# A change to a kernel

A Trainium2 kernel in raw Bass. Each change is traced through the code before it is run; then its result is given, and at the end why.

## The inputs

The reference program's inputs, by name, type and shape:

~~~text
x: float32 [1354, 256]
adj: float32 [1354, 1354]
L0_gnn_Wq: float32 [256, 256]
L0_gnn_bq: float32 [256]
L0_gnn_Wk: float32 [256, 256]
L0_gnn_bk: float32 [256]
L0_gnn_Wv: float32 [256, 256]
L0_gnn_bv: float32 [256]
L1_gnn_W_sa: float32 [256, 256]
L1_gnn_a_sa: float32 [1, 512]
L1_gnn_W_gcnb: float32 [256, 256]
L1_gnn_b_gcnb: float32 [256]
L1_gnn_Wa: float32 [1, 512]
L1_gnn_ba: float32 [1]
L1_gnn_Wb: float32 [1, 512]
L1_gnn_bb: float32 [1]
L2_gnn_W: float32 [256, 256]
L2_gnn_b: float32 [256]
L3_gnn_W: float32 [256, 256]
L3_gnn_U: float32 [256, 256]
~~~

## The kernel

This version passes the check below. Parts that the changes do not touch are left out, as marked.

~~~python
from contextlib import ExitStack
import concourse.bass as bass
from concourse import mybir
ALU = mybir.AluOpType
ACT = mybir.ActivationFunctionType
AX_X = mybir.AxisListType.X
F32 = mybir.dt.float32
F32R = mybir.dt.float32r
BF16 = mybir.dt.bfloat16
P = 128
N = 1354
D = 256
C = D // P
NB = -(-N // P)
LAST = N - (NB - 1) * P
W = D + 2
WA = D + 4
# ... lines 18 to 24 stand in the diff
SLOTS = 15
SLOTS3 = 18
LAG3 = 15
RING = 3
RAMPS = 8
# ... lines 30 to 33 left out
TINY = 2.0 ** -60
# ... lines 35 to 40 stand in the diff
    return blocks(g)[-1] + 1
def summed2(n):
    return SUMS2.index(n) + 1
# ... lines 44 to 53 left out
def item_bank(kind, b):
    return ITEM_BANKS[ITEMS.index((kind, b))]
class Banks:
    def __init__(self, scores, shifts, moved, values, sums):
        self.scores, self.shifts, self.moved, self.values, self.sums = scores, shifts, moved, values, sums
B0 = Banks([0, 1], [2, 3], [7, 3], [6, 5], [4, 5, 6, 7])
B3 = Banks([4, 5], [6, 7], [6, 7], [1, 2], [0, 1, 2, 3])
# ... lines 61 to 63 left out
TOTALS_BANK, COPY_BANK = 2, 3
OWN_W = [2 * NB - 1] + [n for n in range(2 * NB, NT) if n % 3 != 2]
XB_BANKS, XA_BANKS = [4, 5, 6, 7], [0, 1, 2, 3]
Y_BANKS = [[4, 5], [6, 7], [2, 3]]
# ... lines 68 to 76 left out
def graph_layers_kernel(nc, x, adjT, wq, wk, wvT, wsa, wgcn, w2, w3, w3T, u3T, asa, cols, rws, eye, out):
    with ExitStack() as ctx:
        def sb(name, shape, dt=F32, home=ctx):
            return home.enter_context(nc.sbuf_tensor(name, shape, dt))
        def sem(name):
            return ctx.enter_context(nc.semaphore(name))
        def sems(name, n):
            return [sem(f"{name}{k}") for k in range(n)]
        def f(ap):
            return ap.bitcast(F32)
        x_sb = sb("x_sb", [P, NB, D])
        adjT_sb = sb("adjT_sb", [P, NB, N])
        big_hi, big_lo = sb("big_hi", [P, NB * W], F32R), sb("big_lo", [P, NB * W], F32R)
# ... lines 90 to 92 left out
        h_mid = sb("h_mid", [P, NB, C, P])
        with ExitStack() as early:
            p_hi, p_lo = sb("p_hi", [P, RING, BANK], F32R, early), sb("p_lo", [P, RING, BANK], F32R, early)
        more = sb("more", [P, 2 * RING, BANK])
        v_hi, v_lo = sb("v_hi", [P, NB, W], F32R), sb("v_lo", [P, NB, W], F32R)
# ... lines 98 to 102 left out
        s_sb = sb("s_sb", [P, SLOTS, BANK])
        with ExitStack() as early:
            m_masks = sb("m_masks", [P, 2, BANK], F32R, early)
        m_sb = sb("m_sb", [P, 2, BANK])
# ... lines 107 to 113 left out
        raw_a, raw_b = sb("raw_a", [P, C, WA]), sb("raw_b", [P, C, W])
# ... lines 115 to 117 left out
        w_lo = sb("w_lo", [P, RING, BANK], F32R)
        rows_sb = sb("rows_sb", [P, 3 * D + 2])
        cols_sb = sb("cols_sb", [P, 6, C])
        ident = sb("ident", [P, P])
        z_buf = sb("z_buf", [P, 4, D])
# ... lines 123 to 130 left out
        tail_lo = sb("tail_lo", [P, 1, W], F32R)
# ... lines 132 to 135 left out
        sx = sb("sx", [P, NB, 4])
        minus_r, e_left = sb("minus_r", [P, NB]), sb("e_left", [P, NB])
# ... lines 138 to 142 left out
        sal = sb("sal", [P, NB])
# ... lines 144 to 151 stand in the diff
        def staged(k):
            return s_sb[:, k, :].rearrange("p (c n) -> p c n", c=C)
        totals = [t[:, :, :].rearrange("p c n -> p (c n)")[:, 0:BANK] for t in (raw_a, raw_b)]
        w_full = [t.rearrange("p b d -> p (b d)") for t in (z_buf[:, 0:2, :], z_buf[:, 2:4, :], asa_sb[:, :, :])]
# ... lines 156 to 158 left out
        left = s_sb[:, 0:3, :]
        t2 = s_sb[:, 3:7, :].rearrange("p (u h) (b d) -> p u (h b) d", u=2, d=D)
        w2_hi, w2_lo = [w_lo[:, k, :].rearrange("p (c n) -> p c n", c=C) for k in (2, 1)]
# ... lines 162 to 190 stand in the diff
            elif n < 4:
                t = m_masks[:, n - 2, :]
            elif n == 4:
                t = spare_mask
            elif n < 8:
                t = mid_hi[:, (n - 5) * BANK:(n - 4) * BANK]
            elif n < 10:
                t = s_masks[:, n - 1, :]
            elif n < 13:
                k = (0, 1280, 2304)[n - 10]
                t = mid_lo[:, k:k + BANK]
            elif n < 19 or n == NT - 1:
                t = (p_hi if n < 16 or n == NT - 1 else p_lo)[:, (n - 13) % RING if n < 19 else 0, :]
            elif n < 25:
                t = s_masks[:, n - 10, :]
            else:
                t = s_masks[:, n - 25, :]
            return t[0:rows(n % NB), 0:CW[n // NB]]
        def y_part(t, gi, m):
            return t[:, m, gi * BANK:gi * BANK + CW[gi]]
        def out2_part(b):
            return ps[0:rows(b), P2_BANKS[b], 0:D]
# ... lines 213 to 219 stand in the diff
        def turned(b, layer):
            return ps[:, TURNED[layer][b], 0:D].rearrange("p (c n) -> p c n", c=C)
# ... lines 222 to 227 left out
        wsa_in, wg_in, w2_in, w3_in, asa_in = (sem(n) for n in ("wsa_in", "wg_in", "w2_in", "w3_in", "asa_in"))
        x_in, a_in = sems("x_in", NG), sems("a_in", 6)
        out_sent, pads_set, prep_v = sem("out_sent"), sem("pads_set"), sem("prep_v")
# ... lines 231 to 235 left out
        zd, zt, hhi, hlo, h_set = (sem(n) for n in ("zd", "zt", "hhi", "hlo", "h_set"))
        x_add = sems("x_add", 4)
        t_mm, t_hi, t_lo = sems("t_mm", 2), sems("t_hi", 2), sems("t_lo", 2)
        v_mm, vhi, vlo = sems("v_mm", 2), sems("vhi", 2), sem("vlo")
        s_mm, s_add, s_max, s_sub = sems("s_mm", 2), sems("s_add", 2), sems("s_max", 2), sems("s_sub", 2)
        mt_mm, mx_red, mx_sum, mx_set, mb_mm = (sems("mt_mm", 2), sems("mx_red", 2), sem("mx_sum"), sems("mx_set", 2),
                                                sems("mb_mm", 2))
        phi, pf, plo, agg = sem("phi"), sems("pf", 2), sem("plo"), sems("agg", 2)
# ... lines 244 to 246 left out
        g_mm, ghi, glo, h_mm, h1hi, h1lo, sx_set = (
            sem(n) for n in ("g_mm", "ghi", "glo", "h_mm", "h1hi", "h1lo", "sx_set"))
        left_mm, left_set, row_hi, row_lo = (sem(n) for n in ("left_mm", "left_set", "row_hi", "row_lo"))
        right_set, el_set, el_eps = sem("right_set"), sem("el_set"), sem("el_eps")
        ahi, alo, alo_odd, xb_mm, xa_mm = sem("ahi"), sem("alo"), sem("alo_odd"), sem("xb_mm"), sem("xa_mm")
        masked, ramp_done, e_hi, e_f, e_lo = (sem(n) for n in ("masked", "ramp_done", "e_hi", "e_f", "e_lo"))
        zz_set, zz_max, t2_set, ez_set, ral_set, t2_scaled = (
            sem(n) for n in ("zz_set", "zz_max", "t2_set", "ez_set", "ral_set", "t2_scaled"))
        share_step, joined, th_set = (sem(n) for n in ("share_step", "joined", "th_set"))
# ... lines 256 to 262 stand in the diff
            if value > 0:
                eng.wait_ge(s, value)
# ... lines 265 to 274 left out
        def products(eng, out_ap, lhs, rhs, first, last):
            eng.matmul(out_ap, lhs[0], rhs[0], start=first, stop=False)
            eng.matmul(out_ap, lhs[0], rhs[1], start=False, stop=False)
            return eng.matmul(out_ap, lhs[1], rhs[0], start=False, stop=last)
        block = ctx.enter_context(nc.Block())
        @block.sync
        def _(sp):
            def weight(dst, src, signal):
                sp.dma_start(dst, src.rearrange("(c p) n -> p c n", p=P)).then_inc(signal, 16)
# ... lines 284 to 308 left out
            weight(w3T_sb[:, :, :], w3T, lw_in)
# ... lines 310 to 344 stand in the diff
            sp.wait_ge(out_sent, 16 * NB)
        @block.gpsimd
        def _(pool):
            pool.memset(x_sb[64:P, NB - 1, :], 0.0).then_inc(pads_set, 1)
# ... lines 349 to 354 stand in the diff
                ins = pool.tensor_tensor(mr_all[:, b0:b1, 1], mr_all[:, b0:b1, 1], mhalf[:, 0:1].broadcast_to((P, b1 - b0)),
# ... lines 356 to 388 left out
            def sides(gi):
# ... lines 390 to 393 left out
                pool.tensor_scalar(e_left[:, b0:b1], e_left[:, b0:b1], EPS, None, ALU.mult).then_inc(el_eps, 1)
            def adj_lo(n):
                pool.wait_ge(ahi, n + 1)
# ... lines 397 to 403 stand in the diff
            sides(1)
# ... lines 405 to 415 left out
            def plus_eye(b):
                r, n = rows(b), (b // PER) * NB + b
# ... lines 418 to 423 stand in the diff
                plus_eye(b)
# ... lines 425 to 431 left out
            def add_total(n):
                gi, j = n // NB, n % NB
                pool.wait_ge(pf[1], n + 1)
                r = totals[gi % 2][0:rows(j), 0:CW[gi]]
                if j == 1:
                    wait(pool, tot_mm, gi - 1)
# ... lines 438 to 444 stand in the diff
                add_total(n)
        @block.scalar
        def _(act):
            def split(k, dst, src, scale=1.0):
                act.activation(dst, src, ACT.Copy, scale=scale).then_inc(whi[k], 1)
            def z(b, layer):
                act.wait_ge(ln, NG * layer + b // PER + 1)
                wait(act, zt, turns_before(layer) + b - 3)
                act.activation(z_buf[:, b % 4, :], x_sb[:, b, :], ACT.Identity, bias=mr_all[:, b, 0:1],
                               scale=mr_all[:, b, 1:2]).then_inc(zd, 1)
            def h_full(b):
# ... lines 456 to 462 stand in the diff
                act.activation(z_buf[:, b % 4, :], x_sb[:, b, :], ACT.Identity, bias=mr_all[:, b, 0:1],
                               scale=mr_all[:, b, 1:2]).then_inc(zd, 1)
            def h2_hi(b):
                r = rows(b)
                act.wait_ge(xb_mm, NT)
                act.wait_ge(ln, NG * 2 + b // PER + 1)
                act.activation(g[0][0:r, b, 0:D], x_sb[0:r, b, :], ACT.Relu, bias=mr_all[0:r, b, 0:1],
# ... lines 470 to 476 stand in the diff
                    dst = tT[0][:, m, gi * BANK:gi * BANK + CW[gi]]
# ... lines 478 to 482 left out
            def values(b, a):
# ... lines 484 to 488 left out
                if a == 0:
                    act.activation(r_all[0:rows(b), b:b + 1], ps[0:rows(b), bank, D:D + 1], ACT.Identity,
                                   bias=bqc[0:rows(b), 0:1]).then_inc(r_set, 1)
                act.activation(dst, ps[0:rows(b), bank, 0:D], ACT.Copy).then_inc(vhi[a], 1)
            def exps(n):
# ... lines 494 to 499 stand in the diff
                    act.wait_ge(wext_set, 1)
                    for part in a_in:
# ... lines 502 to 505 left out
                act.activation(signs(k), adjT_sb[0:rows(k), k, :], ACT.Sign).then_inc(nz_set, 1)
            def degree(k):
                act.wait_ge(nz_set, k + 1)
# ... lines 509 to 526 stand in the diff
                act.wait_ge(left_mm, gi + 1)
                act.wait_ge(plo, 2 * SLOTS + gi + 1)
                bank = item_bank("left", gi)
# ... lines 530 to 596 left out
            def adj_hi(n):
# ... lines 598 to 612 stand in the diff
                    if gi == 2:
                        act.wait_ge(x_add[1], b % PER + 1)
                    act.activation(t2[0:rows(b), gi % 2, b % PER, :], ps[0:rows(b), XB_BANKS[b % PER], 0:D],
# ... lines 616 to 729 left out
            def exp3(n):
                act.wait_ge(s_sub[1], n + 1)
                act.activation(slot3(n), slot3(n), ACT.Exp, scale=-1.0 / TINY).then_inc(pf[1], 1)
            def w_hi(n):
                w_done(act, n)
# ... lines 735 to 741 stand in the diff
# ... lines 742 to 754 left out
        def _(dve):
# ... lines 756 to 767 left out
            def aggr(b, layer):
                dve.wait_ge(st, NB * layer + b + 1)
                dve.bn_aggr(mr_all[:, b, :], x_stats[:, b, :]).then_inc(mv, 1)
                if b + 1 == last_of(b // PER):
                    g0 = b // PER * PER
                    dve.wait_ge(mv, NB * layer + b + 1)
                    dve.tensor_scalar(mr_all[:, g0:b + 1, 0], mr_all[:, g0:b + 1, 0], -1.0, None, ALU.mult)
                    dve.tensor_scalar(mr_all[:, g0:b + 1, 1], mr_all[:, g0:b + 1, 1], EPS, None, ALU.add).then_inc(veps, 1)
# ... lines 776 to 782 stand in the diff
                    bank = (T3_BANKS[gi] if a else B0.moved)[m]
                    at_ = slice(gi * BANK, gi * BANK + CW[gi])
# ... lines 785 to 797 left out
            def add(n):
# ... lines 799 to 801 left out
# ... lines 802 to 808 stand in the diff
                bank = (B3 if a else B0).shifts[gi % 2]
# ... lines 810 to 820 left out
            def running(n, a, op):
                gi, j = n // NB, n % NB
# ... lines 823 to 831 stand in the diff
# ... lines 832 to 842 left out
            def shift(n, a):
                gi, j = n // NB, n % NB
# ... lines 845 to 855 stand in the diff
                b0, b1 = blocks(gi)[0], last_of(gi)
                banks = slice(B0.sums[0], B0.sums[0] + b1 - b0)
                dve.reciprocal(rinv[:, b0:b1], ps[:, banks, D]).then_inc(rinv_set[0], 1)
                for b in blocks(gi):
                    r, bank = rows(b), B0.sums[b % PER]
                    dve.wait_ge(rinv_set[0], gi + 1)
                    dve.scalar_tensor_tensor(out=x_sb[0:r, b, :], in0=ps[0:r, bank, 0:D], scalar=rinv[0:r, b:b + 1],
# ... lines 863 to 874 stand in the diff
                dve.tensor_tensor(v_lo[0:r, b, 0:D], ps[0:r, bank, 0:D], f(v_hi[0:r, b, 0:D]),
                                  ALU.subtract).then_inc(h1lo, 1)
# ... lines 877 to 992 left out
            def adj_lo(n):
                dve.wait_ge(ahi, n + 1)
# ... lines 995 to 1001 stand in the diff
                    dve.wait_ge(plo, NT)
                dve.tensor_scalar(sum1(n), adj_tile(n), 0.0, FAR, ALU.is_equal, ALU.mult).then_inc(masked, 1)
            def ramp(n):
                gi, j = n // NB, n % NB
# ... lines 1006 to 1017 stand in the diff
                dve.wait_ge(xb_mm, NB * (gi + 1))
                dve.wait_ge(sx_set, b1)
# ... lines 1020 to 1050 left out
            def mask_2(n):
# ... lines 1052 to 1055 left out
                elif 5 <= n < 13:
                    dve.wait_ge(xb_mm, NT)
                elif 13 <= n < 19:
# ... lines 1059 to 1065 stand in the diff
                    dve.wait_ge(ln, NG * 3)
                    dve.tensor_scalar(z_buf[:, b % 4, :], x_sb[:, b, :], mr_all[:, b, 1:2], mr_all[:, b, 0:1], ALU.mult,
# ... lines 1068 to 1217 left out
            def add3(n):
                gi, j = n // NB, n % NB
# ... lines 1220 to 1226 stand in the diff
                    wait(dve, tot_add, 10 * (k // NB) + max(k % NB, 1))
                if gi and j == 0:
# ... lines 1229 to 1235 stand in the diff
                dve.wait_ge(phi, NT + n - 2)
                dve.wait_ge(w_copied, n - 2)
                dve.tensor_tensor(full3(n), slot3(n), adj_tile(n), ALU.mult).then_inc(w_own, 1)
            def weights3_lo(n):
# ... lines 1240 to 1246 stand in the diff
                dve.wait_ge(vhi[1], b + 1)
                dve.tensor_tensor(g[1][0:r, b, 0:D], ps[0:r, bank, 0:D], f(g[0][0:r, b, 0:D]), ALU.subtract).then_inc(vlo, 1)
# ... lines 1249 to 1318 left out
        def _(pe):
            def turn(b, layer):
                pe.wait_ge(zd, NB * layer + b + 1)
                if turned_before(b, layer):
# ... lines 1323 to 1328 stand in the diff
                    for c in range(C):
# ... lines 1330 to 1344 left out
                return ins
# ... lines 1346 to 1357 stand in the diff
                bank = (B3 if a else B0).values[b % 2]
# ... lines 1359 to 1383 left out
            def score(n, a):
                gi, j = n // NB, n % NB
                banks, layer = (B3, 3) if a else (B0, 0)
# ... lines 1387 to 1398 stand in the diff
            def turn_max(gi, a):
                bank = (B3 if a else B0).shifts[gi % 2]
# ... lines 1401 to 1407 left out
            def spread_max(gi, a):
                bank = (B3 if a else B0).shifts[gi % 2]
                pe.wait_ge(mx_set[a], gi + 1)
                for b in blocks(gi):
                    k = b % PER
# ... lines 1413 to 1421 stand in the diff
                    mine = slice((b % PER) * P, (b % PER) * P + rows(b))
                    out_ap = ps[0:rows(b), banks[b % PER], 0:cols_]
                    pe.matmul(out_ap, left_[0][0:k, n % RING, mine], right_[0][0:k, j, 0:cols_], start=(j == 0), stop=False)
                    pe.matmul(out_ap, left_[0][0:k, n % RING, mine], right_[1][0:k, j, 0:cols_], start=False, stop=False)
                before_lo()
                for b in blocks(gi):
                    mine = slice((b % PER) * P, (b % PER) * P + rows(b))
# ... lines 1429 to 1444 stand in the diff
                pe.wait_ge(phi, n + 1)
                if n == 0:
                    h_done(pe, 0, NB)
                    pe.wait_ge(vlo, NB)
# ... lines 1449 to 1456 stand in the diff
                             x_add[0]).then_inc(agg[0], 1)
# ... lines 1458 to 1513 left out
            def project_g(b):
                h_done(pe, 1, b + 1)
# ... lines 1516 to 1528 stand in the diff
                for b in blocks(gi):
# ... lines 1530 to 1566 left out
            def aggregate_b(n):
# ... lines 1568 to 1570 left out
                if n == 0:
                    pe.wait_ge(h1lo, 6)
# ... lines 1573 to 1585 stand in the diff
                pe.wait_ge(h1lo, n % NB + 1)
                if n == 0:
# ... lines 1588 to 1597 stand in the diff
                             joined).then_inc(xa_mm, 1)
# ... lines 1599 to 1691 left out
# ... lines 1692 to 1697 stand in the diff
                    pe.wait_ge(t_lo[1], 2 * NG)
                    h_done(pe, 3, NB)
# ... lines 1700 to 1718 stand in the diff
                if n < NT - 1:
                    ins.then_inc(agg[1], 1)
# ... lines 1721 to 1768 left out
def kernel(**inputs):
# ... lines 1770 to 1773 left out
# ... lines 1774 to 1780 stand in the diff
        "wsa": a["L1_gnn_W_sa"], "wgcn": a["L1_gnn_W_gcnb"], "w2": a["L2_gnn_W"],
        "w3": a["L3_gnn_W"], "w3T": a["L3_gnn_W"].T, "u3T": a["L3_gnn_U"].T,
# ... lines 1783 to 1798 left out
~~~

## The check

Each version is built for the chip and then run in the instruction-level simulator with its race detector on. The run must end, and the outputs must be finite and agree with the reference within bounds. A version can fail by a data race, a semaphore race, a deadlock, NaN or inf, wrong values, a read of memory that it has not written, or a refusal by the build. The simulator fills memory that was never written with NaN and refuses most reads of bytes that still belong to an earlier tile.

## Change 1, to the kernel above

~~~diff
--- before.py
+++ after.py
@@ -18,7 +18,11 @@
 BANK = 512
 PER = BANK // P
 NG = -(-NB // PER)
-REST, REST_B = 3 * LAST - P, 3 * (LAST + 1) - P
+TWICE = 52
+ONCE = LAST - TWICE
+KEYS = LAST + TWICE
+SHIFTED = slice(96, 96 + ONCE)
+DOUBLED = [("0", 10), ("0", 21), ("0", 32), ("b", 10), ("a", 10), ("b", 21), ("a", 21), ("b", 32)] + [("3", n) for n in ()]
 NT = NG * NB
 CW = [min(BANK, N - g * BANK) for g in range(NG)]
 LAG = 15
@@ -35,6 +39,10 @@
 HALF_SCALE = 0.5 * D ** -0.5
 def rows(b):
     return LAST if b == NB - 1 else P
+def keys(b):
+    return KEYS if b == NB - 1 else P
+def doubled(kind, n):
+    return DOUBLED.index((kind, n)) + 1
 def blocks(g):
     return range(g * PER, min((g + 1) * PER, NB))
 def last_of(g):
@@ -144,8 +152,8 @@
         deg = sb("deg", [P, NB])
         rdeg = sb("rdeg", [P, NB])
         rb = sb("rb", [P, NB])
-        hT0 = [t[:, 0:C * N].rearrange("p (c n) -> p c n", c=C) for t in (big_hi, big_lo)]
-        hT3 = [t[:, :, :].rearrange("p b w -> p (b w)")[:, 0:C * N].rearrange("p (c n) -> p c n", c=C) for t in (v_hi, v_lo)]
+        hT0 = [t[:, 0:C * (N + TWICE)].rearrange("p (c n) -> p c n", c=C) for t in (big_hi, big_lo)]
+        hT3 = [t[:, :, :].rearrange("p b w -> p (b w)")[:, 0:C * (N + TWICE)].rearrange("p (c n) -> p c n", c=C) for t in (v_hi, v_lo)]
         g = [t[:, :].rearrange("p (b w) -> p b w", w=W) for t in (big_hi, big_lo)]
         tT = [t[:, 0:C * N].rearrange("p (c n) -> p c n", c=C) for t in (mid_hi, mid_lo)]
         at = [t[:, 0:RING * BANK].rearrange("p (r n) -> p r n", r=RING) for t in (mid_hi, mid_lo)]
@@ -162,29 +170,29 @@
         bv_row, b2_row, g_row = rows_sb[:, 0:D], rows_sb[:, D:2 * D], rows_sb[:, 2 * D:]
         bq_col, bk_col = cols_sb[:, 0, :], cols_sb[:, 1, :]
         def slot(n):
-            return s_sb[0:rows(n % NB), n % SLOTS, 0:CW[n // NB]]
+            return s_sb[0:keys(n % NB), n % SLOTS, 0:CW[n // NB]]
         def slot3(n):
             k = n % SLOTS3
-            return (s_sb[:, k, :] if k < SLOTS else more[:, k - SLOTS, :])[0:rows(n % NB), 0:CW[n // NB]]
+            return (s_sb[:, k, :] if k < SLOTS else more[:, k - SLOTS, :])[0:keys(n % NB), 0:CW[n // NB]]
         def sum1(n):
-            return s_sb[0:rows(n % NB), 7 + n % RAMPS, 0:CW[n // NB]]
+            return s_sb[0:keys(n % NB), 7 + n % RAMPS, 0:CW[n // NB]]
         def full3(n):
-            return w_full[n % RING][0:rows(n % NB), 0:CW[n // NB]]
+            return w_full[n % RING][0:keys(n % NB), 0:CW[n // NB]]
         def sum3(b):
             bank, col = SUMS3[b // PER][b % PER]
             return ps[0:rows(b), bank, col:col + D]
         def ring(t, n):
+            return t[0:keys(n % NB), n % RING, 0:CW[n // NB]]
+        def own(t, n):
             return t[0:rows(n % NB), n % RING, 0:CW[n // NB]]
+        def shifted(t, n):
+            return t[SHIFTED, n % RING, 0:CW[n // NB]]
         def adj_tile(n):
             gi, j = n // NB, n % NB
-            return adjT_sb[0:rows(j), j, gi * BANK:gi * BANK + CW[gi]]
-        def rows_b(j):
-            return rows(j) + (1 if j == NB - 1 else 0)
-        def adj_ring(t, n):
-            return t[0:rows_b(n % NB), n % RING, 0:CW[n // NB]]
-        def adj_tile_b(n):
+            return adjT_sb[0:keys(j), j, gi * BANK:gi * BANK + CW[gi]]
+        def adj_rows(n, r):
             gi, j = n // NB, n % NB
-            return adjT_sb[0:rows_b(j), j, gi * BANK:gi * BANK + CW[gi]]
+            return adjT_sb[0:r, j, gi * BANK:gi * BANK + CW[gi]]
         def mask_tile(n):
             if n < 2:
                 t = mid_hi[:, (n + 3) * BANK:(n + 4) * BANK]
@@ -213,7 +221,7 @@
         def signs(k):
             return (nz, nz_more)[k % 2][0:rows(k), 0:N]
         def h_block(b, layer):
-            return [t[:, :, b * P:b * P + rows(b)] for t in (hT3 if layer == 3 else hT0)]
+            return [t[:, :, b * P:b * P + keys(b)] for t in (hT3 if layer == 3 else hT0)]
         ps = ctx.enter_context(nc.psum_tensor("ps", [P, 8, BANK], F32))
         def half_product(m):
             return ps[:, 7 - 4 * m, 0:C * (P + 2)].rearrange("p (k n) -> p k n", k=C)
@@ -256,7 +264,7 @@
         p2_mm, h2hi, h2lo, mask2, agg2 = (sem(n) for n in ("p2_mm", "h2hi", "h2lo", "mask2", "agg2"))
         rb_set, pre_add, y_hi, y_lo = (sem(n) for n in ("rb_set", "pre_add", "y_hi", "y_lo"))
         count_add, count_mm = sem("count_add"), sem("count_mm")
-        v_fill, g_fill, p_fill, at_fill = sem("v_fill"), sem("g_fill"), sem("p_fill"), sem("at_fill")
+        v_fill, g_fill, twice_set = sem("v_fill"), sem("g_fill"), sem("twice_set")
         eye_add, w_set, tot_add, tot_mm, last_sum = (sem(n) for n in ("eye_add", "w_set", "tot_add", "tot_mm", "last_sum"))
         w_own, w_copied = sem("w_own"), sem("w_copied")
         def wait(eng, s, value):
@@ -310,35 +318,21 @@
             weight(u3T_sb[:, :, :], u3T, lw_in)
             sp.wait_ge(wlo[1], 1)
             weight(raw_b[:, :, 0:D], wgcn, wg_in)
-            def fill_left(t, n, depth, made, value, signal):
-                k, slot_, cols_ = depth, n % RING, slice(0, CW[n // NB])
-                sp.wait_ge(made, value)
-                sp.dma_start(f(t[0][k:P, slot_, cols_]), f(t[0][0:P - k, slot_, cols_])).then_inc(signal, 16)
-                sp.dma_start(f(t[1][k:2 * k - P + k, slot_, cols_]), f(t[0][P - k:k, slot_, cols_])).then_inc(signal, 16)
-            def fill_right(made, cols_):
+            def fill_values(made, cols_):
                 sp.wait_ge(made, NB)
-                sp.dma_start(f(v_hi[LAST:P, NB - 1, 0:cols_]), f(v_lo[0:P - LAST, NB - 1, 0:cols_])).then_inc(v_fill, 16)
+                sp.dma_start(f(v_hi[LAST:KEYS, NB - 1, 0:cols_]), f(v_lo[ONCE:LAST, NB - 1, 0:cols_])).then_inc(v_fill, 16)
                 sp.dma_start(f(tail_lo[0:LAST, 0, :]), f(v_hi[0:LAST, NB - 1, :])).then_inc(v_fill, 16)
-                sp.dma_start(f(tail_lo[LAST:REST, 0, :]), f(v_lo[P - LAST:LAST, NB - 1, :])).then_inc(v_fill, 16)
-            fill_right(vlo, W)
-            for n in (NB - 1, 2 * NB - 1, NT - 1):
-                fill_left((p_hi, p_lo), n, LAST, phi, n + 1, p_fill)
+                sp.dma_start(f(tail_lo[SHIFTED, 0, :]), f(v_lo[0:ONCE, NB - 1, :])).then_inc(v_fill, 16)
+            fill_values(vlo, W)
+            sp.wait_ge(glo, NB)
+            sp.dma_start(f(g[0][LAST:KEYS, NB - 1, :]), f(tail_lo[ONCE:LAST, 0, :])).then_inc(g_fill, 16)
+            sp.dma_start(f(g[1][SHIFTED, NB - 1, :]), f(tail_lo[0:ONCE, 0, :])).then_inc(g_fill, 16)
+            sp.wait_ge(g_mm, NB)
+            weight(raw_b[:, :, 0:D], w3, w3_in)
+            sp.wait_ge(g_fill, 32)
+            fill_values(h1lo, D)
             sp.wait_ge(h_mm, NB)
             weight(raw_a[:, :, 0:D], w2, w2_in)
-            sp.wait_ge(g_mm, NB)
-            weight(raw_b[:, :, 0:D], w3, w3_in)
-            sp.wait_ge(glo, NB)
-            k = LAST + 1
-            sp.dma_start(f(g[0][k:P, NB - 1, :]), f(g[1][0:P - k, NB - 1, :])).then_inc(g_fill, 16)
-            sp.dma_start(f(g[1][k:REST_B, NB - 1, :]), f(g[1][P - k:k, NB - 1, :])).then_inc(g_fill, 16)
-            fill_right(h1lo, D)
-            sp.wait_ge(g_fill, 32)
-            sp.dma_start(f(g[1][0:k, NB - 1, :]), f(g[0][0:k, NB - 1, :])).then_inc(g_fill, 16)
-            for gi in range(NG):
-                n = NB * gi + NB - 1
-                fill_left(at, n, LAST + 1, ahi, n + 1, at_fill)
-                if gi < 2:
-                    fill_left((p_hi, p_lo), n, LAST, e_hi, n + 1, p_fill)
             for b in range(NB):
                 sp.wait_ge(x_add[3], b + 1)
                 sp.dma_start(out[b * P:b * P + rows(b), :], x_sb[0:rows(b), b, :]).then_inc(out_sent, 16)
@@ -349,6 +343,8 @@
             pool.wait_ge(pads_set, 1)
             pool.memset(mhalf[:, :], -0.5).then_inc(pads_set, 1)
             pool.wait_ge(pads_set, 2)
+            pool.memset(f(tail_lo[64:P, 0, :]), 0.0).then_inc(pads_set, 1)
+            pool.wait_ge(pads_set, 3)
             def norm(layer, gi):
                 b0, b1 = blocks(gi)[0], last_of(gi)
                 pool.wait_ge(veps, NG * layer + gi + 1)
@@ -397,7 +393,7 @@
                 wait(pool, xb_mm, n - 2)
                 if n < RING:
                     pool.wait_ge(h_mm, 2 * n + 2)
-                pool.tensor_tensor(adj_ring(at[1], n), adj_tile_b(n), f(adj_ring(at[0], n)), ALU.subtract).then_inc(alo_odd, 1)
+                pool.tensor_tensor(own(at[1], n), adj_rows(n, rows(n % NB)), f(own(at[0], n)), ALU.subtract).then_inc(alo_odd, 1)
             sides(0)
             adj_lo(1)
             norm(1, 2)
@@ -418,6 +414,10 @@
                 pool.wait_ge(mask2, n + 1)
                 pool.tensor_tensor(adjT_sb[0:r, b, b * P:b * P + r], adjT_sb[0:r, b, b * P:b * P + r], ident[0:r, 0:r],
                                    ALU.add).then_inc(eye_add, 1)
+                if b == NB - 1:
+                    pool.wait_ge(eye_add, NB)
+                    again = adjT_sb[64:KEYS, b, b * P + ONCE:N]
+                    pool.tensor_tensor(again, again, ident[64:KEYS, LAST:KEYS], ALU.add).then_inc(eye_add, 1)
             norm(2, 2)
             norm(3, 0)
             for b in range(NB):
@@ -438,7 +438,7 @@
                     pool.tensor_tensor(r, slot3(n - 1), slot3(n), ALU.add).then_inc(tot_add, 1)
                 elif j > 1:
                     pool.wait_ge(tot_add, 10 * gi + j - 1)
-                    pool.tensor_tensor(r, r, slot3(n), ALU.add).then_inc(tot_add, 1)
+                    pool.tensor_tensor(r, r, slot3(n)[0:rows(j), :], ALU.add).then_inc(tot_add, 1)
             for n in range(NT):
                 if n not in OWN_W:
                     weights3(n)
@@ -456,7 +456,7 @@
                 act.wait_ge(zt, turns_before(1) + b + 1)
                 if b == 0:
                     act.wait_ge(s_mm[0], NT)
-                act.activation(h_mid[:, b, :, 0:rows(b)], turned(b, 1)[:, :, 0:rows(b)], ACT.Relu).then_inc(h_set, 1)
+                act.activation(h_mid[:, b, :, 0:keys(b)], turned(b, 1)[:, :, 0:keys(b)], ACT.Relu).then_inc(h_set, 1)
             def z2(b):
                 act.wait_ge(ln, NG * 2 + b // PER + 1)
                 wait(act, h2lo, b - 3)
@@ -470,7 +470,7 @@
                                scale=mr_all[0:r, b, 1:2]).then_inc(h2hi, 1)
             def h_hi(b, layer):
                 act.wait_ge(zt, turns_before(layer) + b + 1)
-                act.activation(h_block(b, layer)[0], turned(b, layer)[:, :, 0:rows(b)], ACT.Relu).then_inc(hhi, 1)
+                act.activation(h_block(b, layer)[0], turned(b, layer)[:, :, 0:keys(b)], ACT.Relu).then_inc(hhi, 1)
             def t_hi_part(gi, a, parts=(0, 1)):
                 for m in parts:
                     bank = (T3_BANKS[gi] if a else B0.moved)[m]
@@ -494,6 +494,8 @@
                 act.wait_ge(s_sub[0], n + 1)
                 wait(act, agg[0], n - 2)
                 act.activation(ring(p_hi, n), slot(n), ACT.Exp, scale=2.0).then_inc(phi, 1)
+                if n % NB == NB - 1:
+                    act.activation(shifted(p_lo, n), slot(n)[0:ONCE, :], ACT.Exp, scale=2.0).then_inc(twice_set, 1)
                 act.activation(slot(n), slot(n), ACT.Exp, scale=2.0).then_inc(pf[0], 1)
             def nonzero(k):
                 if k == 0:
@@ -509,18 +511,19 @@
                 act.activation(signs(k), signs(k), ACT.Square, accum_out=deg[0:rows(k), k:k + 1]).then_inc(nz_sum, 1)
             def g_hi(b):
                 act.wait_ge(g_mm, b + 1)
+                bank = item_bank("g", b)
                 if b == NB - 1:
-                    act.wait_ge(row_lo, 1)
-                bank = item_bank("g", b)
+                    act.wait_ge(row_lo, 2)
+                    act.activation(g[1][0:LAST, b, :], ps[0:LAST, bank, 0:W], ACT.Copy).then_inc(ghi, 1)
                 act.activation(g[0][0:rows(b), b, :], ps[0:rows(b), bank, 0:W], ACT.Copy).then_inc(ghi, 1)
             def g_row_hi():
                 act.wait_ge(row_in, 16)
                 act.wait_ge(s_mm[0], NT)
-                act.activation(g[0][64:LAST + 1, NB - 1, :], g_row[64:LAST + 1, :], ACT.Copy).then_inc(row_hi, 1)
+                act.activation(g[0][96:P, NB - 1, :], g_row[96:P, :], ACT.Copy).then_inc(row_hi, 1)
             def h1_hi(b):
                 act.wait_ge(h_mm, b + 1)
                 bank = item_bank("h", b)
-                act.activation(sx[0:rows(b), b, :], ps[0:rows(b), bank, D:WA], ACT.Copy).then_inc(sx_set, 1)
+                act.activation(sx[0:keys(b), b, :], ps[0:keys(b), bank, D:WA], ACT.Copy).then_inc(sx_set, 1)
                 act.wait_ge(agg[0], 2 * NB + b + 1)
                 act.activation(v_hi[0:rows(b), b, 0:D], ps[0:rows(b), bank, 0:D], ACT.Copy).then_inc(h1hi, 1)
             def lay_left(gi):
@@ -598,15 +601,20 @@
                 wait(act, xb_mm, n - 2)
                 if n == 0:
                     act.wait_ge(s_mm[0], NT)
-                act.activation(adj_ring(at[0], n), adj_tile_b(n), ACT.Copy).then_inc(ahi, 1)
+                act.activation(at[0][:, n % RING, 0:CW[n // NB]], adj_rows(n, P), ACT.Copy).then_inc(ahi, 1)
+                if n % NB == NB - 1:
+                    act.activation(shifted(at[1], n), adj_rows(n, ONCE), ACT.Copy).then_inc(twice_set, 1)
             def exp1(n):
                 act.wait_ge(ramp_done, n + 1)
                 wait(act, xa_mm, n - 2)
                 j = n % NB
                 act.wait_ge(right_set, j // PER + 1)
-                bias = minus_r[0:rows(j), j:j + 1]
+                bias = minus_r[0:keys(j), j:j + 1]
                 act.activation(ring(p_hi, n), sum1(n), ACT.Exp, bias=bias, scale=SLOPE - 1.0).then_inc(e_hi, 1)
                 act.activation(sum1(n), sum1(n), ACT.Exp, bias=bias, scale=SLOPE - 1.0).then_inc(e_f, 1)
+                if ("a", n) in DOUBLED:
+                    act.wait_ge(e_hi, n + 1)
+                    act.activation(shifted(p_lo, n), f(ring(p_hi, n))[0:ONCE, :], ACT.Copy).then_inc(twice_set, 1)
             def empty_b(gi):
                 act.wait_ge(zz_set, gi + 1)
                 for b in blocks(gi):
@@ -735,7 +743,8 @@
                 wait(act, agg[1], n - 2)
                 act.activation(ring(p_lo, n), full3(n), ACT.Copy).then_inc(phi, 1)
                 act.wait_ge(plo, NT + n)
-                act.activation(ps[0:rows(n % NB), COPY_BANK, 0:CW[n // NB]], full3(n), ACT.Copy).then_inc(w_copied, 1)
+                act.activation(ps[0:rows(n % NB), COPY_BANK, 0:CW[n // NB]], full3(n)[0:rows(n % NB), :], ACT.Copy).then_inc(
+                    w_copied, 1)
             t_hi_part(2, 1)
             values(8, 1)
             exp3(0)
@@ -776,7 +785,7 @@
             def h_lo(b, layer):
                 hi, lo = h_block(b, layer)
                 dve.wait_ge(hhi, (NB if layer else 0) + b + 1)
-                dve.scalar_tensor_tensor(out=lo, in0=turned(b, layer)[:, :, 0:rows(b)], scalar=0.0, in1=f(hi), op0=ALU.max,
+                dve.scalar_tensor_tensor(out=lo, in0=turned(b, layer)[:, :, 0:keys(b)], scalar=0.0, in1=f(hi), op0=ALU.max,
                                          op1=ALU.subtract).then_inc(hlo, 1)
             def t_lo_part(gi, a, parts=(0, 1)):
                 for m in parts:
@@ -802,7 +811,7 @@
                 wait(dve, plo, n - SLOTS + 1)
                 if n == 11:
                     dve.wait_ge(col_mm, 1)
-                dve.tensor_tensor(slot(n), ps[0:rows(j), B0.scores[n % 2], 0:CW[gi]], adj_tile(n),
+                dve.tensor_tensor(slot(n), ps[0:keys(j), B0.scores[n % 2], 0:CW[gi]], adj_tile(n),
                                   ALU.add).then_inc(s_add[0], 1)
             def top(gi, a, op):
                 k = len(blocks(gi))
@@ -823,9 +832,9 @@
                 if j == 0:
                     return
                 dve.wait_ge(s_add[a], n + 1)
-                m, mine = m_sb[0:rows(j), gi % 2, 0:CW[gi]], slot3 if a else slot
+                m, mine = m_sb[0:keys(j), gi % 2, 0:CW[gi]], slot3 if a else slot
                 if a and gi:
-                    far = ps[0:rows(j), B3.shifts[gi % 2], 0:CW[gi]]
+                    far = ps[0:keys(j), B3.shifts[gi % 2], 0:CW[gi]]
                     wait(dve, s_max[a], 10 * gi + min(j, 9) - 1 if j > 1 else 0)
                     if j != 9:
                         dve.tensor_tensor(far, far, mine(n), op).then_inc(s_max[a], 1)
@@ -845,11 +854,11 @@
                 bank, mine = (B3 if a else B0).shifts[gi % 2], slot3 if a else slot
                 dve.wait_ge(mb_mm[a], gi + 1)
                 dve.wait_ge(s_max[a], 10 * (gi + 1))
-                dve.tensor_tensor(mine(n), mine(n), ps[0:rows(j), bank, 0:CW[gi]], ALU.subtract).then_inc(s_sub[a], 1)
+                dve.tensor_tensor(mine(n), mine(n), ps[0:keys(j), bank, 0:CW[gi]], ALU.subtract).then_inc(s_sub[a], 1)
             def weights_lo(n):
                 dve.wait_ge(pf[0], n + 1)
                 wait(dve, agg[0], n - 2)
-                dve.tensor_tensor(ring(p_lo, n), slot(n), f(ring(p_hi, n)), ALU.subtract).then_inc(plo, 1)
+                dve.tensor_tensor(own(p_lo, n), slot(n)[0:rows(n % NB), :], f(own(p_hi, n)), ALU.subtract).then_inc(plo, 1)
             def add_out(gi):
                 dve.wait_ge(agg[0], NB * (gi + 1))
                 dve.wait_ge(bv_add, NB + 1)
@@ -863,12 +872,18 @@
                                              in1=x_sb[0:r, b, :], op0=ALU.mult, op1=ALU.add).then_inc(x_add[0], 1)
             def g_lo(b):
                 r, bank = rows(b), item_bank("g", b)
-                dve.wait_ge(ghi, b + 1)
-                dve.tensor_tensor(g[1][0:r, b, :], ps[0:r, bank, 0:W], f(g[0][0:r, b, :]), ALU.subtract).then_inc(glo, 1)
+                lo = g[1][0:r, b, :]
+                if b == NB - 1:
+                    dve.wait_ge(agg[0], NT)
+                    lo = tail_lo[0:r, 0, :]
+                dve.wait_ge(ghi, NB + 1 if b == NB - 1 else b + 1)
+                dve.tensor_tensor(lo, ps[0:r, bank, 0:W], f(g[0][0:r, b, :]), ALU.subtract).then_inc(glo, 1)
             def g_row_lo():
                 dve.wait_ge(row_hi, 1)
-                dve.tensor_tensor(g[1][64:LAST + 1, NB - 1, :], g_row[64:LAST + 1, :], f(g[0][64:LAST + 1, NB - 1, :]),
-                                  ALU.subtract).then_inc(row_lo, 1)
+                dve.memset(f(g[1][64:96, NB - 1, :]), 0.0).then_inc(row_lo, 1)
+                both = g[0][96:P, NB - 1, :]
+                dve.scalar_tensor_tensor(out=both, in0=f(both), scalar=ident[96:P, P - 1:P], in1=g_row[96:P, :], op0=ALU.mult,
+                                         op1=ALU.subtract).then_inc(row_lo, 1)
             def h1_lo(b):
                 r, bank = rows(b), item_bank("h", b)
                 dve.wait_ge(h1hi, b + 1)
@@ -995,7 +1010,7 @@
                 wait(dve, xb_mm, n - 2)
                 if n < RING:
                     dve.wait_ge(h_mm, 2 * n + 2)
-                dve.tensor_tensor(adj_ring(at[1], n), adj_tile_b(n), f(adj_ring(at[0], n)), ALU.subtract).then_inc(alo, 1)
+                dve.tensor_tensor(own(at[1], n), adj_rows(n, rows(n % NB)), f(own(at[0], n)), ALU.subtract).then_inc(alo, 1)
             def mask(n):
                 wait(dve, e_lo, n - RAMPS + 1)
                 if n == 0:
@@ -1006,12 +1021,12 @@
                 dve.wait_ge(masked, n + 1)
                 dve.wait_ge(left_set, gi + 1)
                 dve.wait_ge(sx_set, j + 1)
-                dve.scalar_tensor_tensor(out=sum1(n), in0=left[0:rows(j), gi, 0:CW[gi]], scalar=sx[0:rows(j), j, 0:1],
+                dve.scalar_tensor_tensor(out=sum1(n), in0=left[0:keys(j), gi, 0:CW[gi]], scalar=sx[0:keys(j), j, 0:1],
                                          in1=sum1(n), op0=ALU.add, op1=ALU.max).then_inc(ramp_done, 1)
             def e_lo_part(n):
                 dve.wait_ge(e_f, n + 1)
                 wait(dve, xa_mm, n - 2)
-                dve.tensor_tensor(ring(p_lo, n), sum1(n), f(ring(p_hi, n)), ALU.subtract).then_inc(e_lo, 1)
+                dve.tensor_tensor(own(p_lo, n), sum1(n)[0:rows(n % NB), :], f(own(p_hi, n)), ALU.subtract).then_inc(e_lo, 1)
             def sums_b(gi):
                 b0, b1 = blocks(gi)[0], last_of(gi)
                 banks = slice(XB_BANKS[0], XB_BANKS[0] + b1 - b0)
@@ -1059,7 +1074,7 @@
                     dve.wait_ge(xa_mm, NT)
                 elif n == NT - 1:
                     dve.wait_ge(agg2, summed2(13))
-                dve.tensor_scalar(mask_tile(n), adj_tile(n), 0.0, None, ALU.not_equal).then_inc(mask2, 1)
+                dve.tensor_scalar(mask_tile(n), adj_rows(n, rows(n % NB)), 0.0, None, ALU.not_equal).then_inc(mask2, 1)
             def h2_lo(b):
                 r = rows(b)
                 if b >= 8:
@@ -1220,7 +1235,7 @@
                 dve.wait_ge(s_mm[1], n + 1)
                 for b in range(NB):
                     if (b // PER) * NB + b == n:
-                        dve.wait_ge(eye_add, b + 1)
+                        dve.wait_ge(eye_add, b + 2 if b == NB - 1 else b + 1)
                 if n >= SLOTS3:
                     k = n - SLOTS3
                     dve.wait_ge(w_set, k + 1)
@@ -1229,7 +1244,7 @@
                     dve.scalar_tensor_tensor(out=ps[:, B3.shifts[gi % 2], 0:CW[gi]], in0=adj_tile(n), scalar=0.0,
                                              in1=ps[:, B3.scores[n % 2], 0:CW[gi]], op0=ALU.is_le, op1=ALU.subtract)
                 dve.scalar_tensor_tensor(out=slot3(n), in0=adj_tile(n), scalar=0.0,
-                                         in1=ps[0:rows(j), B3.scores[n % 2], 0:CW[gi]], op0=ALU.is_le,
+                                         in1=ps[0:keys(j), B3.scores[n % 2], 0:CW[gi]], op0=ALU.is_le,
                                          op1=ALU.subtract).then_inc(s_add[1], 1)
             def times_s(n):
                 dve.wait_ge(pf[1], n + 1)
@@ -1240,7 +1255,7 @@
                 dve.wait_ge(phi, NT + n + 1)
                 dve.wait_ge(w_copied, n + 1)
                 wait(dve, agg[1], n - 2)
-                dve.tensor_tensor(ring(w_lo, n), ps[0:rows(n % NB), COPY_BANK, 0:CW[n // NB]], f(ring(p_lo, n)),
+                dve.tensor_tensor(own(w_lo, n), ps[0:rows(n % NB), COPY_BANK, 0:CW[n // NB]], f(own(p_lo, n)),
                                   ALU.subtract).then_inc(plo, 1)
             def values3_lo(b):
                 r, bank = rows(b), B3.values[b % 2]
@@ -1323,6 +1338,10 @@
                     h_done(pe, layer, turned_before(b, layer))
                 for c in range(C):
                     ins = pe.transpose(turned(b, layer)[:, c, :], z_buf[:, b % 4, c * P:(c + 1) * P], ident[:, :])
+                if b == NB - 1:
+                    for c in range(C):
+                        ins = pe.matmul(turned(b, layer)[:, c, LAST:KEYS], z_buf[0:LAST, b % 4, c * P:(c + 1) * P],
+                                        ident[0:LAST, ONCE:LAST], start=True, stop=True)
                 ins.then_inc(zt, 1)
             def weight_product(bank, lhsT, rhs, halves=range(C)):
                 for m in halves:
@@ -1346,12 +1365,12 @@
             def project(out_ap, b, layer, w, n):
                 h = h_block(b, layer)
                 for c in range(C):
-                    ins = products(pe, out_ap, (h[0][:, c, :], h[1][:, c, :]), (w[0][:, c, 0:n], w[1][:, c, 0:n]),
+                    ins = products(pe, out_ap, (h[0][:, c, 0:rows(b)], h[1][:, c, 0:rows(b)]), (w[0][:, c, 0:n], w[1][:, c, 0:n]),
                                    c == 0, c == C - 1)
                 return ins
-            def project_full(out_ap, b, w, n):
+            def project_full(out_ap, b, w, n, r):
                 for c in range(C):
-                    ins = pe.matmul(out_ap, h_mid[:, b, c, 0:rows(b)], w[:, c, 0:n], start=(c == 0), stop=(c == C - 1))
+                    ins = pe.matmul(out_ap, h_mid[:, b, c, 0:r], w[:, c, 0:n], start=(c == 0), stop=(c == C - 1))
                 return ins
             def values(b, a):
                 layer = 3 if a else 0
@@ -1387,12 +1406,12 @@
                 h_done(pe, layer, j + 1)
                 hT = hT3 if a else hT0
                 wait(pe, s_add[a], n - 1)
-                at_, mine = slice(gi * BANK, gi * BANK + CW[gi]), slice(j * P, j * P + rows(j))
+                at_, mine = slice(gi * BANK, gi * BANK + CW[gi]), slice(j * P, j * P + keys(j))
                 for c in range(C):
                     if a == 0 and n == 0 and c:
                         values(1, 0)
                     pe.wait_ge(t_lo[a], 2 * gi + c + 1)
-                    ins = products(pe, ps[0:rows(j), banks.scores[n % 2], 0:CW[gi]],
+                    ins = products(pe, ps[0:keys(j), banks.scores[n % 2], 0:CW[gi]],
                                    (hT[0][:, c, mine], hT[1][:, c, mine]), (tT[0][:, c, at_], tT[1][:, c, at_]),
                                    c == 0, c == C - 1)
                 ins.then_inc(s_mm[a], 1)
@@ -1413,9 +1432,9 @@
                     ins = pe.transpose(ps[:, bank, k * P:(k + 1) * P], mx[:, gi % 2, k:k + 1].broadcast_to((P, P)),
                                        ident[:, :])
                 ins.then_inc(mb_mm[a], 1)
-            def weighted(n, banks, left_, right_, cols_, before_lo, emptied, depth=rows):
+            def weighted(n, banks, left_, right_, cols_, before_lo, emptied):
                 gi, j = n // NB, n % NB
-                k = depth(j)
+                k = rows(j)
                 for b in blocks(gi):
                     if j == 0 and b >= PER:
                         pe.wait_ge(emptied, b - PER + 1)
@@ -1429,16 +1448,17 @@
                     ins = pe.matmul(ps[0:rows(b), banks[b % PER], 0:cols_], left_[1][0:k, n % RING, mine],
                                     right_[0][0:k, j, 0:cols_], start=False, stop=(j == NB - 1))
                 return ins
-            def weighted_last(n, banks, left_, right_, cols_, before_lo):
+            def weighted_last(kind, n, banks, left_, right_, cols_, before_lo):
                 gi = n // NB
-                depths = (P, right_[1].shape[0])
                 for u in range(2):
                     if u:
                         before_lo()
+                        pe.wait_ge(twice_set, doubled(kind, n))
+                    k = right_[u].shape[0]
                     for b in blocks(gi):
                         mine = slice((b % PER) * P, (b % PER) * P + rows(b))
-                        ins = pe.matmul(ps[0:rows(b), banks[b % PER], 0:cols_], left_[u][0:depths[u], n % RING, mine],
-                                        right_[u][0:depths[u], 0:cols_], start=False, stop=(u == 1))
+                        ins = pe.matmul(ps[0:rows(b), banks[b % PER], 0:cols_], left_[u][0:k, n % RING, mine],
+                                        right_[u][:, 0:cols_], start=False, stop=(u == 1))
                 return ins
             def aggregate0(n):
                 gi = n // NB
@@ -1449,8 +1469,8 @@
                     pe.wait_ge(t_lo[0], 2 * NG)
                 if n % NB == NB - 1:
                     pe.wait_ge(v_fill, 48)
-                    pe.wait_ge(p_fill, 32 * (gi + 1))
-                    weighted_last(n, B0.sums, (p_hi, p_lo), (v_hi[:, NB - 1, :], tail_lo[0:REST, 0, :]), W,
+                    pe.wait_ge(pads_set, 3)
+                    weighted_last("0", n, B0.sums, (p_hi, p_lo), (v_hi[0:KEYS, NB - 1, :], tail_lo[0:96 + ONCE, 0, :]), W,
                                   lambda: pe.wait_ge(plo, n + 1)).then_inc(agg[0], 1)
                 else:
                     weighted(n, B0.sums, (p_hi, p_lo), (v_hi, v_lo), W, lambda: pe.wait_ge(plo, n + 1),
@@ -1516,13 +1536,13 @@
                 pe.wait_ge(wext_set, 2)
                 pe.wait_ge(wg_in, 16)
                 bank = item("g", b)
-                project_full(ps[0:rows(b), bank, 0:W], b, raw_b, W).then_inc(g_mm, 1)
+                project_full(ps[0:rows(b), bank, 0:W], b, raw_b, W, rows(b)).then_inc(g_mm, 1)
             def project_h(b):
                 h_done(pe, 1, b + 1)
                 pe.wait_ge(wext_set, 1)
                 pe.wait_ge(wsa_in, 16)
                 bank = item("h", b)
-                project_full(ps[0:rows(b), bank, 0:WA], b, raw_a, WA).then_inc(h_mm, 1)
+                project_full(ps[0:keys(b), bank, 0:WA], b, raw_a, WA, keys(b)).then_inc(h_mm, 1)
             def lay_left(gi):
                 bank = item("left", gi)
                 pe.wait_ge(sx_set, last_of(gi))
@@ -1573,13 +1593,12 @@
                     pe.wait_ge(sx_set, 6)
                     pe.wait_ge(x_add[0], NB)
                 if n % NB == NB - 1:
-                    pe.wait_ge(g_fill, 48)
-                    pe.wait_ge(at_fill, 32 * (gi + 1))
-                    weighted_last(n, XB_BANKS, at, (g[0][:, NB - 1, :], g[1][0:REST_B, NB - 1, :]), W,
+                    pe.wait_ge(g_fill, 32)
+                    weighted_last("b", n, XB_BANKS, at, (g[0][:, NB - 1, :], g[1][0:96 + ONCE, NB - 1, :]), W,
                                   lambda: pe.wait_ge(alo_odd if n % 2 else alo, n // 2 + 1)).then_inc(xb_mm, 1)
                 else:
                     weighted(n, XB_BANKS, at, g, W, lambda: pe.wait_ge(alo_odd if n % 2 else alo, n // 2 + 1),
-                             t2_set, rows_b).then_inc(xb_mm, 1)
+                             t2_set).then_inc(xb_mm, 1)
             def aggregate_a(n):
                 gi = n // NB
                 pe.wait_ge(e_hi, n + 1)
@@ -1588,10 +1607,9 @@
                     pe.wait_ge(left_set, NG)
                     pe.wait_ge(h1lo, NB)
                     h_done(pe, 1, NB)
-                if n % NB == NB - 1 and gi < 2:
+                if ("a", n) in DOUBLED:
                     pe.wait_ge(v_fill, 96)
-                    pe.wait_ge(p_fill, 32 * (NG + gi + 1))
-                    weighted_last(n, XA_BANKS, (p_hi, p_lo), (v_hi[:, NB - 1, :], tail_lo[0:REST, 0, :]), W,
+                    weighted_last("a", n, XA_BANKS, (p_hi, p_lo), (v_hi[0:KEYS, NB - 1, :], tail_lo[0:96 + ONCE, 0, :]), W,
                                   lambda: pe.wait_ge(e_lo, n + 1)).then_inc(xa_mm, 1)
                 else:
                     weighted(n, XA_BANKS, (p_hi, p_lo), (v_hi, v_lo), W, lambda: pe.wait_ge(e_lo, n + 1),
@@ -1692,6 +1710,7 @@
             def aggregate3(n):
                 gi, j = n // NB, n % NB
                 k = rows(j)
+                twice = ("3", n) in DOUBLED
                 pe.wait_ge(phi, NT + n + 1)
                 if n == 0:
                     pe.wait_ge(vlo, 2 * NB)
@@ -1700,19 +1719,27 @@
                 if n == 2 * NB:
                     pe.wait_ge(s_add[1], NT)
                     pe.wait_ge(s_sub[1], 2 * NB)
+                if twice:
+                    pe.wait_ge(g_fill, 80)
                 for b in blocks(gi):
                     if gi < 2 and j == 0 and b % 2 == 0:
                         wait(pe, x_add[3], b - PER + 2)
                     mine = slice((b % PER) * P, (b % PER) * P + rows(b))
+                    if twice:
+                        pe.matmul(sum3(b), p_lo[0:KEYS, n % RING, mine], g[0][0:KEYS, j, 0:D], start=False, stop=False)
+                        continue
                     pe.matmul(sum3(b), p_lo[0:k, n % RING, mine], g[0][0:k, j, 0:D], start=(j == 0 and (gi == 2 or b % 2 == 0)),
                               stop=False)
                     pe.matmul(sum3(b), p_lo[0:k, n % RING, mine], g[1][0:k, j, 0:D], start=False, stop=False)
                 if n == NT - 1:
                     add_up(2)
                 pe.wait_ge(plo, NT + n + 1)
+                if twice:
+                    pe.wait_ge(twice_set, doubled("3", n))
                 for b in blocks(gi):
                     mine = slice((b % PER) * P, (b % PER) * P + rows(b))
-                    ins = pe.matmul(sum3(b), w_lo[0:k, n % RING, mine], g[0][0:k, j, 0:D], start=False,
+                    right = tail_lo[0:96 + ONCE, 0, 0:D] if twice else g[0][0:k, j, 0:D]
+                    ins = pe.matmul(sum3(b), w_lo[0:96 + ONCE if twice else k, n % RING, mine], right, start=False,
                                     stop=(j == NB - 1 and (gi == 2 or b % 2 == 1)))
                     if n == NT - 1:
                         ins.then_inc(last_sum, 1)
@@ -1774,7 +1801,8 @@
     a = {k: _np.asarray(v) for k, v in inputs.items()}
     padded = _np.zeros((NB * P, N), a["adj"].dtype)
     padded[:N] = a["adj"].T
-    padded[N] = 1.0
+    padded[N:N + TWICE] = padded[N - TWICE:N]
+    padded[N + TWICE:] = -1.0
     laid = {
         "x": a["x"], "adjT": padded.reshape(NB, P, N).transpose(1, 0, 2),
         "wq": a["L0_gnn_Wq"], "wk": a["L0_gnn_Wk"], "wvT": a["L0_gnn_Wv"].T,
~~~

### Trace

1. Hunks in order.
- Constants: LAST = 1354 − 1280 = 74, TWICE 52, ONCE 22, KEYS 126, SHIFTED 96:118, and DOUBLED with eight entries.
- `keys` and `doubled` are new. hT0 and hT3 widen to C·1406 columns.
- slot, slot3, sum1, full3, ring and adj_tile use `keys`; `own`, `shifted` and `adj_rows` are new.
- `twice_set` replaces `p_fill` and `at_fill`. SP fills are rewritten and reordered.
- Pool: tail_lo memset, own adj_lo, second diagonal add, sliced total.
- ACT: h_mid and h_hi widths, shifted copies in exps, adj_hi and exp1, g_hi writing g[1], g_row on 96:128, sx on 126 rows.
- DVE: widths, g_lo into tail_lo, g_row_lo, eye_add 12.
- PE: extra matmuls in `turn`, slices in projections, scores on 126 rows, weighted_last, aggregate3 branches.
- Host: rows N..N+51 repeat the last 52, then two rows of −1.

2. Space. hT0 needs 2·1406 = 2812 of the 2838 columns in big_hi; hT3 needs the same of 11·258 = 2838. No allocation grows.

3. Repeated keys. `turn` at b = 10 computes out[:, c, 74:126] = z_buf[0:74].T @ ident[0:74, 22:74], which is z rows 22..73. start=True on a written bank clears bits, not data, over the bank by the Trainium skill's PSUM page, so the transposed data stays. Output is 128 × 52, and `zt` still rises once, after the last matmul. The transposes write the same columns earlier on PE, whose matmuls complete in program order. h_hi, h_lo and h_mid then read 126 columns, all written.

4. Layer 0 at n = 10, slot 1. p_hi[0:126] carries exp rows 0..73 and repeats of 22..73. The first matmul uses v_hi[0:126], rows 74:126 being v_lo[22:74]. This gives hi·hi everywhere and hi·lo for keys 22..73. The second has p_lo[0:74] against tail_lo = v_hi, and rows 96:118 as p_hi[0:22] against v_lo[0:22]. The terms are complete and none is doubled. The sum column stays right if v_lo's columns beyond D are zero, as the old whole-W fill also needed.

5. Are rows 74:96 finite? p_lo slot 1 was written at n = 7 by `own` on 128 rows. For n = 21 the previous user is 18, for n = 32 it is 29, both 128 rows. tail_lo[74:96] is zero by the Pool memset, and PE waits pads_set 3. Finite times zero adds nothing.

6. Does that memset race with the SP write of tail_lo[0:74], which overlaps at rows 64:74? Pool waits pads_set 3 before any norm. `ln` gates z, z gates `zt`, and that leads to values and `vlo`. SP waits `vlo` 11, so the memset comes first.

7. ACT shifted copy in exps. It writes p_lo rows 96:118 after `wait(act, agg[0], n - 2)`, so the aggregate of n − 3 has read the slot. DVE writes 0:74 at this n; the sets are disjoint. DVE at n + 3 waits agg n + 1. Start partitions 0 and 96 with 22 rows stay inside a quadrant. The in-place exp follows on the strict FIFO ACT queue.

8. Counts of `twice_set`: layer 0 gives 1, 2, 3; then b10 = 4, a10 = 5, b21 = 6, a21 = 7, b32 = 8. All come from ACT. Whether ACT calls adj_hi and exp1 in that order lies in omitted lines. PE's wait sits in weighted_last, and ("a", 32) falls to the ordinary branch with k = 74, which reads v_lo directly.

9. The g block. `g_row_hi` fills g[0][96:128] with the rounded row. `g_row_lo` computes both·ident[:,127] − g_row: row 127 is hi − g = −lo, row 126 is −g rounded = −hi. Adjacency rows 126 and 127 are −1 and `adj_hi` copies all 128 rows, so hi + lo results. Only rows 126 and 127 are needed. The row load itself is omitted. Both SBUF inputs start at partition 96.

10. Orders on g. ACT waits row_lo 2 before writing g[1][0:74], after the memset of 64:96. `ghi` ends at 12, and g_lo(10) waits 12. It writes tail_lo only after agg[0] 33, so layer 0 has read it. SP waits glo 11, fills g[0][74:126] and g[1][96:118], then waits g_fill 32 before overwriting tail_lo. Each row of g[0] to 127 and of g[1] to 117 is written. PE waits g_fill 32, the total of the two DMAs.

11. Could g_lo(10) on DVE wait for agg[0] 33 before weights_lo(32)? That sequence is omitted. g writes already needed s_mm[0] 33, and h1_hi(10) itself waits agg[0] 33, so a late position is natural. The printed lines hold no cycle.

12. SP order. The w2 load now follows h1lo 11, and w3 precedes it. raw_b is free after g_mm 11, raw_a after h_mm 11; both waits remain. A user of w2_in ahead of h1lo on ACT or DVE would be needed for a hang; none is printed.
v_fill totals 48 then 96. The second three come after agg[0] 33, so PE's wait for 48 cannot be met by them.

13. Layer b shift. at[1] rows 96:118 are written after xb_mm n − 2; at[1] rows 74:96 hold an older adjacency remainder against zero in g[1][74:96]. DVE or Pool writes 0:74 only.

14. Layer a. sx[0:126] comes from project_h on 126 columns, and the ramp reads it after sx_set. minus_r rows 74:126 come from an omitted line beside e_left[:, b0:b1], which is computed over every partition. exp1 waits e_hi n + 1 before copying p_hi[0:22], and p_lo is free by xa_mm n − 2.

15. Layer 3. The second diagonal add takes adjT_sb[64:126, 10, 1302:1354] and ident[64:126, 74:126]: partition 74 + j meets column 1302 + j, the right node. Rows 64:74 gain zeros. Pool waits mask2 33 and eye_add 11, and add3(32) waits 12. Maxima over repeated keys do not change; totals slice to 74 rows. w products slice to 74 since DOUBLED has no "3", so the g_fill 80 wait is never issued.

16. Host rows: 1354 + 52 = 1406 and 1408 − 1406 = 2 rows of −1. They are outside every `keys` read and enter only through adj_rows(n, P).

17. Weighing. No printed line gives a fault. The riskiest new access is g_lo's reuse of tail_lo, closed by `dve.wait_ge(agg[0], NT)` before it and `sp.wait_ge(g_fill, 32)` after it. The omitted ACT and DVE call orders and the moved w2 load remain as residual risk of a hang or race. The forecast is a pass.

Verdict before the run: it passes the check (chance of passing: 80 in 100).

### Result

The version failed with a data race.

~~~text
RaceCondition: Single-core race (core 0)
WRITE(s_sb) without proper synchronization with prior op READ(s_sb) which is Activation instruction #89, but this WRITE is only synchronized with Activation instructions through #84.
Prior Instruction I-677 : ACT Activation out=[dt.float32r@p_lo_set+147968:[[1536, 22], [1, 512]]] in=[dt.float32@s_sb_set+5120:[[7680, 22], [1, 512]], 0, 2, 0] func=ActivationFunctionType.Exp  update:S[twice_set]++1
Current Instruction I-678 : ACT Activation out=[dt.float32@s_sb_set+5120:[[7680, 126], [1, 512]]] in=[dt.float32@s_sb_set+5120:[[7680, 126], [1, 512]], 0, 2, 0] func=ActivationFunctionType.Exp  update:S[pf0]++1
~~~

## Trying a fix

The message names two ACT instructions: the read, I-677, is #89, and the write, I-678, is ordered only after ACT instructions through #84. In `exps` at n = 10, I-677 is the new `shifted(p_lo, n)` exponential over 22 partitions of `slot(n)`; offset 5120 inside a 7680-element row is 2560 elements before row end, while the count of 126 partitions marks the last key block. I-678 is the in-place `Exp` of that slot. Queue order alone does not order this differently shaped read before the write. A repair can supply its completion: `twice_set` already carries it. Waiting there keeps both exponentials. `exp1` copies from `p_hi` instead, and `adj_hi` overwrites no source, so neither repeats the slip.

~~~diff
--- before.py
+++ after.py
@@ -497,4 +497,5 @@
                 if n % NB == NB - 1:
                     act.activation(shifted(p_lo, n), slot(n)[0:ONCE, :], ACT.Exp, scale=2.0).then_inc(twice_set, 1)
+                    act.wait_ge(twice_set, doubled("0", n))
                 act.activation(slot(n), slot(n), ACT.Exp, scale=2.0).then_inc(pf[0], 1)
             def nonzero(k):
~~~

The waits ask for 1, 2 and 3 at n = 10, 21 and 32, each supplied by the ACT instruction just before, so the read completes before the in-place write and no cycle arises. No `b` increment comes early: `adj_hi(10)` needs `xb_mm`, which follows `x_add[0]` and all of layer 0. No space or total changes. What remains is a fault hidden later, in the `g` block, the left-out call orders or the rewritten fills. Chance of passing: 77 in 100.

The patched version failed with a data race.

~~~text
RaceCondition: Serialization hazard (Pool instruction with Q7 core 0 reading SBUF partitions 64-79 then Pool instruction with Q7 core 4 reading SBUF partitions 64-79): the earlier instruction is Pool instruction #84 and engine Pool is only synchronized with Pool instructions through #83 when the current instruction issues; two Q7 cores both reading, or both writing, the same 16 SBUF partitions at the same time can corrupt data and hang the Pool engine (seen on trn2 hardware). Make the Pool engine wait for the earlier instruction's completion before it issues the current one.
Earlier instruction:
I-301 :  PL TensorTensor wait:S[eye_add]>=11 out=[dt.float32@adjT_sb_set+968058:[[14894, 62], [1, 52]]] in=[dt.float32@adjT_sb_set+968058:[[14894, 62], [1, 52]], dt.float32@ident_set+8266:[[128, 62], [1, 52]]] op=AluOpType.add  update:S[eye_add]++1
Current instruction:
[cut]
~~~

### A second try, on top of the first

The first fault is gone; another one that it hid now shows. The earlier instruction, I-301, Pool #84, is the `again` addition: it waits for `eye_add` 11 and covers 62 partitions from 64, since 968058 is 64 rows of 14894 plus 10·1354 + 1302. Q7 cores are counted from an operand's start partition, so core 0 serves partitions 64-79 there, and core 4 serves them in an instruction that starts at 0. Pool is synchronized only through #83. The current instruction is cut; it is likely a Pool operation in the left-out lines after the last `plus_eye(b)`. The change waits before `again` but not after it. A repair can make Pool wait for `eye_add` 12. Both 64-based memsets already have such waits on `pads_set`.

~~~diff
--- before.py
+++ after.py
@@ -419,4 +419,5 @@
                     again = adjT_sb[64:KEYS, b, b * P + ONCE:N]
                     pool.tensor_tensor(again, again, ident[64:KEYS, LAST:KEYS], ALU.add).then_inc(eye_add, 1)
+                    pool.wait_ge(eye_add, NB + 1)
             norm(2, 2)
             norm(3, 0)
~~~

`eye_add` reaches 12 through `again` itself, eleven increments coming from the blocks before it, so the wait always ends and every later Pool instruction issues after that addition has completed. `add3(32)` waits for the same 12 and is unaffected. No other printed Pool operand starts above partition 0 without a wait after it. A fault that this report hid, in layer 3 or in left-out lines, remains possible but less likely, as the run got far into the kernel. Chance of passing: 82 in 100.

The patched version passed the check.

The run confirms that the two waits clear both reported races; the patched version was not run on a chip. Both keep the whole change. The Pool wait removes a hazard that is real on trn2. Whether the ACT wait does more than satisfy the race detector is not shown by the run. They give up a possible overlap of the shifted exponential with the in-place one, and of `again` with later Pool work. That a "differently shaped read" is what matters is inferred; the message states no such rule. The instruction after `again` was a guess at left-out lines. No other printed place needs mending.

## Why change 1 failed

The first message supplies its rule for these two instructions: the write needs an ordering after the earlier read, even though both are on ScalarE. Before the change, the exp into `p_hi` read the whole of `slot(n)` and the in-place exp wrote exactly that region, and that pair passes. The checker likely exempts an earlier read whose pattern equals that of an in-place rewrite; the message does not say so.

Before the change, the additions in `plus_eye` all started at partition 0, so each core kept its own partitions.

On a chip (not run), the two differ. The Trainium skill's PSUM page calls ScalarE's queue strict FIFO, and its VectorE page reports stale data for a same-engine read-after-write. The first race is a write after a read, and whether it would do harm there is not settled. The second is a hazard on trn2 itself: its message says that two cores both reading, or both writing, the same 16 partitions can corrupt data and hang the Pool engine.

The trace in hindsight. Step 7 went wrong: "The in-place exp follows on the strict FIFO ACT queue." Issue order was taken as enough for the race detector, and the step checked only the destination in `p_lo`. It never compared what the added instruction reads with what the next one writes.

The printed code held a contrast. In `exp1` the same change waits `act.wait_ge(e_hi, n + 1)` and reads `p_hi` instead of `sum1(n)`. That wait orders the copy's read of `p_hi` after its write. Reading `p_hi` is what keeps the copy clear of the in-place rewrite of `sum1(n)`. Step 14 noted the wait, but the trace did not compare the two sources.

Step 15 checked the waits before the second diagonal add and the one in `add3(32)`, but not what Pool itself issues afterwards. The start at partition 64 was in view, and the 64-based memsets each have a Pool wait behind them.

Step 17's "No printed line gives a fault" falls with the pair in `exps`. For the Pool fault only the earlier instruction is shown, and the later one is cut from the message. Its riskiest access, the reuse of `tail_lo`, was not what the detector met.

To carry over. When an instruction is added between a read and an in-place rewrite of a buffer, compare its read region with that rewrite and look for a semaphore between the two, even on one engine. This detector did not accept ACT queue order for a 22-partition read before a 126-partition write. When a Pool operand starts at another partition than its neighbours' operands, see whether a different Q7 core then reads, or writes, the same 16 partitions, and if so look for a Pool wait between the two instructions, on either side of it.
